# A change to a kernel

A Trainium2 kernel in raw Bass. Each change is traced through the code before it is run; then its result is given, and at the end why.

## The inputs

From the reference program:

~~~python
kernel_name = 'mk_seq_postln_d2_jaxref_r8_d93e1b'
~~~

The reference program's inputs, by name, type and shape:

~~~text
L0_attn_hidden_states: float32 [4, 256, 256]
L0_attn_Wq_a: float32 [256, 192]
L0_attn_q_norm_w: float32 [192]
L0_attn_Wq_b: float32 [192, 3072]
L0_attn_Wk_rope: float32 [256, 64]
L0_attn_Wkv_a: float32 [256, 64]
L0_attn_kv_norm_w: float32 [64]
L0_attn_Wkv_b: float32 [64, 4096]
L0_attn_Wo: float32 [2048, 256]
L0_ffn_gate_w: float32 [16, 256]
L0_ffn_gate_up_proj: float32 [16, 256, 256]
L0_ffn_down_proj: float32 [16, 128, 256]
L1_attn_Wq: float32 [256, 2048]
L1_attn_Wk: float32 [256, 512]
L1_attn_Wv: float32 [256, 512]
L1_attn_Wo: float32 [2048, 256]
L1_attn_bo: float32 [256]
L1_ffn_weight: float32 [256, 256]
L1_ffn_bias: float32 [256]
~~~

## The kernel

This version passes the check below. Parts that the changes do not touch are left out, as marked.

~~~python
from contextlib import ExitStack
import numpy as np
import concourse.bass as bass
from concourse import mybir
F32 = mybir.dt.float32
F32R = mybir.dt.float32r
U32 = mybir.dt.uint32
I32 = mybir.dt.int32
BF16 = mybir.dt.bfloat16
ALU = mybir.AluOpType
ACT = mybir.ActivationFunctionType
AX_X = mybir.AxisListType.X
P = 128
B, T, D = 4, 256, 256
NT = B * T // P
KD = D // P
H = 16
PAIRS = H // 2
NOPE, ROPE, DV = 128, 64, 128
QL, KVL = 192, 64
# ... lines 21 to 23 left out
E, FF = 16, 128
LN_EPS, RMS_EPS = 1e-5, 1e-6
NEG = -1e30
TOP = 2
PER_STEP = 1
ROWS = P // PER_STEP
REGION = B * T
UNITS = E * REGION // ROWS
NB = -(-((TOP * B * T + E * (ROWS - 1)) // ROWS) // PER_STEP) * PER_STEP
STEPS = NB // PER_STEP
REGIONS = E + -(-NB * ROWS // REGION)
# ... lines 35 to 41 stand in the diff
EARLY = 4 * ROPE + QD + KVL + 2
QK_COLS = QL + KVL
VO_COLS = KVL + D
def shape_constants():
    pos = np.arange(T, dtype=np.float32)
    def angles(dim):
# ... lines 48 to 68 left out
    query_rows = parts(np.ascontiguousarray(np.broadcast_to(slopes[:, None], (H, T))))
    query_rows += parts((-slopes[:, None] * pos[None, :]).astype(np.float32))
    alibi_queries = np.stack(query_rows, 0)
    alibi_keys = np.stack([pos] * 3 + [np.ones(T, np.float32)] * 3, 0)
# ... lines 73 to 92 left out
def build(nc, a, out, ctx):
    def sb(name, shape, dt=F32, stack=ctx):
        return stack.enter_context(nc.sbuf_tensor(name, shape, dt))
    def sem(name):
        return ctx.enter_context(nc.semaphore(name))
    def sems(prefix, names):
        return dict(**{n: sem(f"{prefix}_{n}") for n in names.split()})
    x_rows = sb("x_rows", [P, NT, W])
    ident = sb("ident", [P, P])
    ident_bf = sb("ident_bf", [P, P], BF16)
# ... lines 103 to 109 left out
    alibi_keys = sb("alibi_keys", [P, T], BF16)
    alibi_queries = sb("alibi_queries", [P, H, T], BF16)
    moments = sb("moments", [P, NT, 2])
    bn_out = sb("bn_out", [P, NT, 6])
    square_sum = sb("square_sum", [P, 2, NT])
    var_eps = sb("var_eps", [P, 2, NT])
    deviation = sb("deviation", [P, 2, NT])
    inv_dev = sb("inv_dev", [P, 2, NT])
    shift = sb("shift", [P, NT])
    table_probe = sb("table_probe", [P, 20])
# ... lines 120 to 146 left out
    bank = ctx.enter_context(nc.psum_tensor("bank", [P, 8, 512], F32))
# ... lines 148 to 168 left out
    wo_full = sb("wo_full", [P, H, D])
    with ExitStack() as experts:
        gu_all = sb("gu_all", [P, E, KD, 2 * FF], F32, experts)
# ... lines 172 to 177 left out
    sb("under_latents", [P, NT * G * (DV + 1)])
# ... lines 179 to 187 left out
    with ExitStack() as moe:
        sb("under_wq_hi", [P, KD, H * DQ], F32, moe)
        wo1_raw = sb("wo1_raw", [P, H, D], F32, moe)
        dn_all = sb("dn_all", [P, E, D], F32, moe)
        gate_raw = sb("gate_raw", [P, KD, E], F32, moe)
        route = sb("route", [P, ROUTE], F32, moe)
        triangles = sb("triangles", [P, 2, P], BF16, moe)
        p_tok = sb("p_tok", [P, NT, E], F32, moe)
        top8 = sb("top8", [P, NT, 8], F32, moe)
# ... lines 197 to 207 stand in the diff
        p_top = sb("p_top", [P, NT, TOP], F32, moe)
        count_at = sb("count_at", [P, E], F32, moe)
        count = sb("count", [P, 1], F32, moe)
        valid = sb("valid", [P, PER_STEP], BF16, moe)
        reached = sb("reached", [P, PER_STEP, NB], BF16, moe)
        block_raw = sb("block_raw", [P, NB], F32, moe)
        block_f = sb("block_f", [P, NB], F32, moe)
        block_at = sb("block_at", [P, NB], I32, moe)
        block_expert = sb("block_expert", [P, NB], I32, moe)
        beyond = sb("beyond", [P, NB], F32, moe)
        row_expert = sb("row_expert", [P, STEPS], F32, moe)
        dest = sb("dest", [P, STEPS], U32, moe)
        with ExitStack() as ffn:
            ffn_w = sb("ffn_w", [P, 2, D], F32, ffn)
            ffn_bw = sb("ffn_bw", [P, 2, D], F32, ffn)
            fw_hi = sb("fw_hi", [P, KD, D], F32R, ffn)
            fw_lo = sb("fw_lo", [P, KD, D], F32R, ffn)
        wkv_raw = sb("wkv_raw", [P, 2, KD, G * DQ], F32, moe)
    x_tok = x_rows[:, :, 0:D]
# ... lines 227 to 234 left out
    key_part = q_sum[:, 1, :].rearrange("p (t f) -> p t f", f=ROPE)
    wa_hi, wa_lo = wa_parts[:, 0], wa_parts[:, 1]
    squares = probs[:].rearrange("p a h n -> p (a h n)").rearrange("p (t n) -> p t n", n=QL)
    xT_raw = x_rows[:].rearrange("p t d -> p (t d)")[:, 0:KD * B * T].rearrange("p (k n) -> p k n", k=KD)
    wk_raw, wv_raw = wkv_raw[:, 0], wkv_raw[:, 1]
    expert_ids, region_at, of_expert = (route[:, i * E:i * E + E] for i in range(3))
# ... lines 241 to 246 stand in the diff
    slots = nc.dram_tensor("slots", (REGIONS * REGION, W), F32, kind="Internal").ap()
    y_rows = nc.dram_tensor("y_rows", (TOP * (B * T + KINDS * REGION), D), F32, kind="Internal").ap()
    x_dram = a["x"].rearrange("b (j p) d -> p (b j) d", p=P)
    out_dram = out.rearrange("b (j p) d -> p (b j) d", p=P)
    x_or_expert_in = [sem(f"x_or_expert_in{b}") for b in range(B)]
    wqk_in = [sem(f"wqk_in{j}") for j in range(2)]
    xg_in = [sem(f"xg_in{j}") for j in range(XG)]
    y_out = [sem(f"y_out{j}") for j in range(4)]
    y_back = [sem(f"y_back{b}") for b in range(B)]
    ld = sems("load", "ident_in early_in tables_in bf_in cleared alibi_in wa_in rope_in wvo_in x_in gate_in wkv1_in wq1_in wo1_in ffn_in "
              "dn_in route_in unused_in scattered stored")
    su = sems("setup", "wa_hi wa_lo tok_done key_raw_done q_squared rms_step rms_var rms_sqrt key_steps "
              "latents lat_done latT_hi_done latT_lo_done q_scaled keyT_done keysT_copied fold_done "
              "fold_scaled fold_T_done fold_q_copied fold_o_done fold_o_copied rope_cols warmed")
# ... lines 261 to 267 stand in the diff
              "k_hi k_lo v_done v_copied ones")
    ff = sems("ffn", "abs_done halved bwT_done bw_hi bw_lo")
    at0 = sems("a0", "w_hi_done w_lo_done q_done cos_done sin_done q_ready scores_done exp_done inv_ready ctx_done "
               "ctx_copied max_step max_ready probs_ready probsT_done probsT_copied")
    at1 = sems("a1", "q_done swap_done cos_done sin_done q_summed q_hi q_ready scores_done capped masked exp_done "
               "ctx_done ctx_norm ctxT_done c_hi c_lo out_done")
    dve_step = sem("dve_step")
# ... lines 275 to 278 left out
    def var_of(norm, b):
        return var_order.index((norm, b)) + 1
    def root_of(norm, b):
        return root_order.index((norm, b)) + 1
    def parts_of(norm, b):
        return B * norm + b + 1
    def new_rows(norm, b):
        return NT * norm + 2 * b + 2
# ... lines 287 to 289 left out
    CTX, QRY = 6, 7
# ... lines 291 to 297 left out
    def x_bank(norm, b):
        return 4 if norm == 1 and b == 0 else MORE
# ... lines 300 to 319 left out
    def fold_bank(s):
        return s % 2
    def turned_bank(s):
        return 2 + s % 2
    def fold_o_bank(c):
        return (2, 3, 0, 1)[c]
    def xT_bank(b):
        return 4 + b
    def steps(eng, body):
        def pair(p, odd, first, more):
            for b in range(B):
                body(p, b, 4 * p + b, (lambda k, b=b: not first or b >= k), True, more, odd)
        pair(0, 0, True, True)
        with eng.Fori(0, PAIRS // 2 - 1) as two:
            pair(2 * two + 1, 1, False, True)
            pair(2 * two + 2, 0, False, True)
# ... lines 336 to 338 left out
    def half_of(odd):
        return slice(2 * P * odd, 2 * P * odd + 2 * P)
# ... lines 341 to 346 left out
    def three_pass(eng, dst, s_hi, s_lo, m_hi, m_lo, start, stop):
        eng.matmul(dst, s_hi, m_hi, start=start, stop=False, skip_group_check=True)
        eng.matmul(dst, s_hi, m_lo, start=False, stop=False, skip_group_check=True)
        return eng.matmul(dst, s_lo, m_hi, start=False, stop=stop, skip_group_check=True)
    def pe_turn(eng, dst, b):
        for k in range(KD):
            for j in range(2):
# ... lines 354 to 361 stand in the diff
        eng.wait_ge(mo["xT_copied"], b + 1)
        x = xT_f32[:, b % 2, :].rearrange("p (k t) -> p k t", k=KD)
        for j in range(2):
            for k in range(KD):
# ... lines 366 to 382 stand in the diff
            eng.wait_ge(at0["ctx_copied"], 4 * (PAIRS - 1) + b + 1)
            if t >= 4:
                eng.wait_ge(ln["y_read"], t - 3)
            for i in range(PAIRS):
                mm = eng.matmul(bank[:, t % 4, 0:D], ctxT0[:, i, t * P:t * P + P], wo_full[:, i, :],
                                start=i == 0, stop=i == PAIRS - 1, skip_group_check=True)
                if i == PAIRS - 1:
                    mm.then_inc(ln["y_done"], 1)
                if i == 1 and t >= 3 and t % 2:
                    pe_transpose_x(eng, b - 1)
                if i == 4 and t >= 3 and t % 2:
                    pe_logits(eng, b - 1)
# ... lines 395 to 400 stand in the diff
    def pe_queries(eng, at, p, b, odd=0):
        m = 4 * p + b
        if b == 0:
            eng.wait_ge(at["w_hi_done"], p + 1)
            eng.wait_ge(at["w_lo_done"], p + 1)
        if not (isinstance(p, int) and m < 3):
            eng.wait_ge(at["sin_done"], m)
        some = slice(T * b, T * b + T)
        for h in range(2):
            dst, head = bank[:, query_bank(p, b), h * T:h * T + T], slice(2 * P * odd + h * P, 2 * P * odd + h * P + P)
            three_pass(eng, dst, w_hi[:, 0, head], w_lo[:, 0, head], latT_hi[:, 0, some], latT_lo[:, 0, some],
                       True, False)
            eng.matmul(dst, w_hi[:, 1, head], latT_hi[:, 1, some], start=False, stop=False, skip_group_check=True)
            mm = eng.matmul(dst, w_lo[:, 1, head], latT_hi[:, 1, some], start=False, stop=True, skip_group_check=True)
        mm.then_inc(at["q_done"], 1)
    def pe_attention0(eng, at):
        def body(p, b, n, lag, own, more, odd):
            if own:
# ... lines 419 to 421 left out
                for h in range(2):
                    dst = bank[:, 2 * (b % 2) + h, :]
                    q = qT[:, h, T * b:T * b + T]
                    eng.matmul(dst[:, 0:T], q[:, P:T], keysT[:, 0, T * b:T * b + T],
                               start=True, stop=False, skip_group_check=True)
                    eng.matmul(dst[:, T:T + P], q[:, 0:P], keysT[:, 0, T * b:T * b + P],
                               start=False, stop=False, skip_group_check=True)
# ... lines 429 to 433 left out
            if lag(2):
# ... lines 435 to 439 left out
                for h in range(2):
                    pt = probsT[:, b % 2, h, :]
                    dst = bank[64 * h:64 * h + 64, CTX, 0:T]
# ... lines 443 to 446 left out
            if lag(1):
# ... lines 448 to 450 left out
                for h in range(2):
                    pr = probs[:, (b - 1) % 2, h, :]
                    dst = probsT_bank[:, h, :]
# ... lines 454 to 458 left out
    def pe_turn_x(eng, norm, b):
        eng.wait_ge(ln["x_new"], new_rows(norm, b))
# ... lines 461 to 469 left out
        pe_turn(eng, bank[:, x_bank(norm, b), :], b).then_inc(ln["xT_done"], 1)
    def pe_keys1(eng, b, j):
        eng.wait_ge(ln["xT_hi_done"], parts_of(1, b))
        eng.wait_ge(ln["xT_lo_done"], parts_of(1, b))
# ... lines 474 to 495 left out
    def pe_queries1(eng, m):
        b, p = divmod(m, PAIRS)
        if p == 0:
            eng.wait_ge(ln["xT_hi_done"], parts_of(1, b))
            eng.wait_ge(ln["xT_lo_done"], parts_of(1, b))
# ... lines 501 to 511 left out
    def pe_scores1(eng, n):
# ... lines 513 to 517 left out
        for tile in range(2):
            dst = bank[:, tile, 0:(2 - tile) * T]
# ... lines 520 to 525 left out
    def pe_context1(eng, n):
# ... lines 527 to 536 left out
        for h in range(2):
            dst = [bank[:, 4 + h, tile * (DV + 1):(tile + 1) * (DV + 1)] for tile in range(2)]
            eng.matmul(dst[0], e[:, h * T:h * T + P], values[0], start=True, stop=True, skip_group_check=True)
            eng.matmul(dst[1], e[:, h * T + P:h * T + T], values[0], start=True, stop=False, skip_group_check=True)
            mm = eng.matmul(dst[1], e[:, 2 * T + h * P:2 * T + h * P + P], values[1], start=False, stop=True,
                            skip_group_check=True)
# ... lines 543 to 553 left out
    def pe_out1(eng, n):
# ... lines 555 to 559 left out
        elif p == 0:
            eng.wait_ge(n2["y_read"], b)
# ... lines 562 to 568 left out
    def pe_ffn(eng, b):
        eng.wait_ge(ln["xT_hi_done"], parts_of(2, b))
        eng.wait_ge(ln["xT_lo_done"], parts_of(2, b))
# ... lines 572 to 639 left out
    def _(pe):
        def project_tokens(b):
            pe.wait_ge(ln["xT_hi_done"], b + 1)
            pe.wait_ge(ln["xT_lo_done"], b + 1)
# ... lines 644 to 648 left out
        def project_queries(j):
            half = slice(512 * j, 512 * j + 512)
# ... lines 651 to 655 left out
        def fold_queries(s):
            if s >= 2:
                pe.wait_ge(su["fold_scaled"], 2 * (s - 1))
            for i in range(2):
                for h in range(2):
                    raw_h = wqk_raw[:, 4 * s + 2 * i + h, :]
                    mm = pe.matmul(bank[64 * h:64 * h + 64, fold_bank(s), i * QD:i * QD + QL], raw_h[:, QL:QK_COLS],
                                   raw_h[:, 0:QL], start=True, stop=True, skip_group_check=True)
            mm.then_inc(su["fold_done"], 1)
        def turn_fold(s):
# ... lines 666 to 668 left out
            for k in range(2):
                for i in range(2):
                    c = (2 * k + i) * P
                    mm = pe.transpose(bank[:, turned_bank(s), c:c + P], fold_T[:, s % 2, i, k * P:k * P + P], ident[:])
            mm.then_inc(su["fold_T_done"], 1)
        def turn_keys(j):
# ... lines 675 to 686 stand in the diff
            project_tokens(b)
        pe.wait_ge(wqk_in[0], 16)
        pe.wait_ge(su["key_raw_done"], 1)
        fold_queries(0)
        pe.wait_ge(wqk_in[1], 16)
        fold_queries(1)
# ... lines 693 to 711 left out
        for c in range(4):
            if c == 2:
                pe.wait_ge(su["keysT_copied"], 2)
            for i in range(2):
                for h in range(2):
                    raw_h = wvo_raw[:, 4 * c + 2 * i + h, :]
                    mm = pe.matmul(bank[64 * h:64 * h + 64, fold_o_bank(c), i * D:i * D + D],
                                   raw_h[:, 0:KVL], raw_h[:, KVL:VO_COLS], start=True, stop=True, skip_group_check=True)
            mm.then_inc(su["fold_o_done"], 1)
        pe.wait_ge(su["fold_o_copied"], 4)
# ... lines 722 to 729 stand in the diff
            pe.matmul(bank[:, 1, 0:PER_STEP], earlier, one.broadcast_to([P, PER_STEP]), start=c == 0, stop=False,
                      skip_group_check=True)
        for c in range(PER_STEP):
            one = valid[:, c:c + 1]
            mm = pe.matmul(bank[:, 1, c:PER_STEP], ident_bf[:], one.broadcast_to([P, PER_STEP - c]), start=False,
                           stop=c == PER_STEP - 1, skip_group_check=True)
        mm.then_inc(mo["table_sums"], 1)
        pe.wait_ge(mo["table_steps"], 2)
        for c in range(PER_STEP):
# ... lines 739 to 745 stand in the diff
                pe.wait_ge(mo["xgT_copied"], k - 1)
            for c in range(KD):
                mm = pe.transpose(bank[:, turned(k), c * P:c * P + P], xg[:, k % XG, c * P:c * P + P], ident[:])
            mm.then_inc(mo["xgT_done"], 1)
        def up(k, experts):
            if k < E and k * PER_STEP < E:
# ... lines 752 to 756 left out
            for c in range(KD):
                for i, e in enumerate(experts):
                    rows = slice(ROWS * i, ROWS * i + ROWS)
                    mm = pe.matmul(bank[rows, up_bank(k), 0:2 * FF], xgT[:, k % 2, c, rows],
                                   gu_all[:, bass.ds(e, 1), c, :].rearrange("p e f -> p (e f)"),
                                   start=c == 0, stop=c == KD - 1, skip_group_check=True)
            mm.then_inc(mo["up_done"], 1)
        def turn_act(k):
# ... lines 765 to 767 left out
            pe.transpose(bank[:, actT_bank(k), 0:P], act_tok[:, k % 2, :], ident[:]).then_inc(mo["actT_done"], 1)
        def down(k, experts):
# ... lines 770 to 772 left out
            for i, e in enumerate(experts):
                rows = slice(ROWS * i, ROWS * i + ROWS)
                mm = pe.matmul(bank[rows, down_bank(k), 0:D], actT[:, k % 2, rows],
                               dn_all[:, bass.ds(e, 1), :].rearrange("p e f -> p (e f)"), start=True, stop=True,
                               skip_group_check=True)
# ... lines 778 to 782 left out
        for i in range(STEPS + 2):
            if i < STEPS:
                experts_of[i] = [pe.value_load(block_expert[0:1, m:m + 1], min_val=0, max_val=E - 1)
                                 for m in range(PER_STEP * i, PER_STEP * i + PER_STEP)]
            if i + 1 < STEPS:
                turn_block(i + 1)
            if i < STEPS:
                up(i, experts_of[i])
            if 1 <= i <= STEPS:
                turn_act(i - 1)
            if i >= 2:
# ... lines 794 to 800 stand in the diff
    def act_first_norm(act):
        def routed(b):
            act.wait_ge(ln["xT_done"], b + 1)
            if b >= 2:
                act.wait_ge(mo["logits_done"], b - 1)
            act.activation(xT_f32[:, b % 2, :], bank[:, xT_bank(b), :], ACT.Copy).then_inc(mo["xT_copied"], 1)
            act_sigmoid(act, b)
        for b in range(B):
# ... lines 809 to 817 stand in the diff
    def act_sigmoid(act, b):
        act.wait_ge(mo["logits_done"], b + 1)
        act.activation(p_tok[:, 2 * b:2 * b + 2, :], bank[:, xT_bank(b), 0:2 * E].rearrange("p (t e) -> p t e", t=2),
                       ACT.Sigmoid).then_inc(mo["sigmoid_done"], 1)
    def act_split_w(act, at, p, odd=0):
# ... lines 823 to 826 left out
    def act_attention0(act, at):
        def body(p, b, n, lag, own, more, odd):
            par = b % 2
            if own:
# ... lines 831 to 835 left out
                for h in range(2):
                    for tile, c0, c1 in ((0, 0, T), (1, T, T + P)):
                        i = 2 * tile + h
                        ins = act.activation(probs[:, par, h, c0:c1], bank[:, 2 * par + h, c0:c1], ACT.Exp,
                                             bias=neg_max[:, par, i:i + 1], scale=q_scale[:, b, tile:tile + 1],
# ... lines 841 to 846 left out
                act.activation(probsT[:, (b - 1) % 2, :, :], probsT_bank, ACT.Copy).then_inc(at["probsT_copied"], 1)
            if lag(2):
                p2, b2 = back(p, b, 2)
                act.wait_ge(at["ctx_done"], n - 1)
                act.activation(ctxT0[:, p2, T * b2:T * b2 + T], bank[:, CTX, 0:T],
# ... lines 852 to 860 stand in the diff
                       ACT.Copy).then_inc(ln["xT_hi_done"], 1)
    def act_swap_halves(act, to, of):
        act.activation(to[0:64], of[64:P], ACT.Copy)
        return act.activation(to[64:P], of[0:64], ACT.Copy)
    def act_swap_keys(act, b, j):
# ... lines 866 to 887 left out
    def act_last_step(act, b):
        act.wait_ge(n3["shift_ready"], b + 1)
        for t in (2 * b, 2 * b + 1):
            act.activation(x_tok[:, t, :], x_tok[:, t, :], ACT.Identity, bias=shift[:, t:t + 1],
                           scale=inv_dev[:, 0, t:t + 1]).then_inc(n3["x_new"], 1)
# ... lines 893 to 987 left out
    def _(act):
        act.wait_ge(ld["wa_in"], 16)
        act.activation(wa_hi, wa_raw[:], ACT.Copy).then_inc(su["wa_hi"], 1)
        for b in range(B):
            act.wait_ge(x_or_expert_in[b], 16)
            act.activation(xT_hi[:, :, T * b:T * b + T], xT_raw[:, :, T * b:T * b + T],
                           ACT.Copy).then_inc(ln["xT_hi_done"], 1)
# ... lines 995 to 1017 left out
        act.activation(deviation[:], var_eps[:], ACT.Sqrt).then_inc(su["rms_sqrt"], 1)
# ... lines 1019 to 1055 left out
        for k in range(STEPS):
# ... lines 1057 to 1059 left out
            if k == 2:
                act.wait_ge(ld["wq1_in"], 16)
                act.wait_ge(ln["y_done"], NT)
            if 2 <= k < 2 + PAIRS:
                act.activation(chunk(wq_hi, k - 2), chunk(wq_full, k - 2), ACT.Copy).then_inc(kv["w_hi"], 1)
        load_table(act, 2 * B + 8, ACT.Sqrt)
        act_layer1(act)
    def dve_binarise(dve, counted):
        def step(ins):
            dve.wait_ge(dve_step, counted(ins))
        dve.wait_ge(ff["abs_done"], 2)
        step(dve.tensor_scalar(square_sum[:, 1, 0:2], square_sum[:, 0, 0:2], 1.0 / D, None, ALU.mult))
        step(dve.tensor_scalar(ffn_bw[:], ffn_w[:], 0.0, 2.0, ALU.is_ge, ALU.mult))
        for o in range(2):
            step(dve.tensor_scalar(ffn_bw[:, o, :], ffn_bw[:, o, :], 1.0, square_sum[:, 1, o:o + 1],
                                   ALU.subtract, ALU.mult))
# ... lines 1076 to 1102 stand in the diff
        dve.wait_ge(dve_step, counted(dve.reciprocal(inv_dev[:, 0, two], deviation[:, 0, two])))
    def dve_normalise(dve, counted, norm, b):
        dve_inverse(dve, counted, norm, b)
        for t in (2 * b, 2 * b + 1):
            dve.tensor_scalar(x_tok[:, t, :], x_tok[:, t, :], moments[:, t, 0:1], inv_dev[:, 0, t:t + 1],
                              ALU.subtract, ALU.mult).then_inc(ln["x_new"], 1)
    def dve_layer1(dve, counted, n_step):
        def add_expert(b, i):
            if i == 0:
                dve.wait_ge(y_back[b], 16)
            else:
                dve.wait_ge(dve_step, n_step[0])
            for t in (2 * b, 2 * b + 1):
                counted(dve.scalar_tensor_tensor(out=x_tok[:, t, :], in0=yg[:, t, i, :], scalar=p_top[:, t, i:i + 1],
                                                 in1=x_tok[:, t, :], op0=ALU.mult, op1=ALU.add))
        def add_y(b):
            dve.wait_ge(n2["rows_added"], b + 1)
            dve.wait_ge(at1["out_done"], PAIRS * b + PAIRS)
            xb = x_tok[:, 2 * b:2 * b + 2, :]
            dve.tensor_tensor(xb, bank[:, Y1, :].rearrange("p (t n) -> p t n", t=2), xb, ALU.add).then_inc(n2["y_read"], 1)
        def add_z(b):
            dve.wait_ge(n3["rows_added"], b + 1)
            dve.wait_ge(n3["z_done"], b + 1)
            xb = x_tok[:, 2 * b:2 * b + 2, :]
            dve.tensor_tensor(xb, bank[:, MORE, :].rearrange("p (t n) -> p t n", t=2), xb, ALU.add).then_inc(n3["z_read"], 1)
        def statistics(norm, b):
            if norm == 1:
                dve.wait_ge(dve_step, n_step[0])
            elif norm == 2:
                dve.wait_ge(n2["y_read"], b + 1)
# ... lines 1133 to 1137 left out
        def shift_of(b):
            two = slice(2 * b, 2 * b + 2)
            dve_inverse(dve, counted, 3, b)
            dve.scalar_tensor_tensor(out=shift[:, two], in0=moments[:, two, 0], scalar=-1.0, in1=inv_dev[:, 0, two],
                                     op0=ALU.mult, op1=ALU.mult).then_inc(n3["shift_ready"], 1)
        def x_lo(norm, b):
            dve.wait_ge(ln["xT_hi_done"], parts_of(norm, b))
            dve.tensor_tensor(x1[:, b, 1, :, :], bank[:, x_bank(norm, b), :].rearrange("p (k t) -> p k t", k=KD),
                              raw(x1[:, b, 0, :, :]), ALU.subtract).then_inc(ln["xT_lo_done"], 1)
        def keys_cos(b, j):
# ... lines 1148 to 1150 left out
            dve.tensor_tensor(pair_view(k_sum[:]), pair_view(bank[:, k_bank(b, j), :]), cos_rows(1),
                              ALU.mult).then_inc(kv["cos_done"], 1)
        def keys_sin(b, j):
            sw = pair_view(k_swapped[:])
            dve.wait_ge(kv["swap_done"], 2 * b + j + 1)
            dve.tensor_tensor(sw, sw, sin_rows(), ALU.mult).then_inc(kv["sin_done"], 1)
        def keys_sum(b, j):
            dve.wait_ge(kv["sin_done"], 2 * b + j + 1)
            dve.wait_ge(kv["cos_done"], 2 * b + j + 1)
            dve.tensor_tensor(k_sum[:], k_sum[:], k_swapped[:], ALU.add).then_inc(kv["k_summed"], 1)
# ... lines 1161 to 1164 left out
        def query_cos(m):
# ... lines 1166 to 1168 left out
            dve.tensor_tensor(pair_view(q_sum[:, m % 2, :]), pair_view(bank[:, query_bank1(m), :]), cos_rows(1),
                              ALU.mult).then_inc(at1["cos_done"], 1)
        def query_sum(m):
            dve.wait_ge(at1["cos_done"], m + 1)
            dve.wait_ge(at1["sin_done"], m + 1)
            dve.tensor_tensor(q_sum[:, m % 2, :], q_sum[:, m % 2, :], swapped[:, m % 2, :],
                              ALU.add).then_inc(at1["q_summed"], 1)
# ... lines 1176 to 1179 left out
        def context_norm(n):
# ... lines 1181 to 1184 left out
            dve.wait_ge(dve_step, counted(dve.reciprocal(inv, ctx_banks[:, :, :, DV])))
            dve.tensor_tensor(ctx_tok[:], ctx_banks[:, :, :, 0:DV], inv.unsqueeze(3).broadcast_to([P, 2, 2, DV]),
                              ALU.mult).then_inc(at1["ctx_norm"], 1)
# ... lines 1188 to 1294 left out
    def y_tiles(b):
        return bank[:, 2 * (b % 2):2 * (b % 2) + 2, 0:D]
    def split_w_low(eng, at, p, odd=0):
# ... lines 1298 to 1304 left out
    def dve_cos(dve, at, p, b):
        m = 4 * p + b
        dve.wait_ge(at["q_done"], m + 1)
        dve.tensor_tensor(qT[:, :, T * b:T * b + T], pair_view(bank[:, query_bank(p, b), :]), cos_rows(0),
                          ALU.mult).then_inc(at["cos_done"], 1)
        if not (isinstance(p, int) and m < 2):
            dve.wait_ge(at["q_ready"], m - 1)
        for to, of in ((64, 96), (96, 64)):
            ins = dve.tensor_tensor(pair_view(swapped[to:to + 32, b % 2, :]),
# ... lines 1314 to 1316 left out
    def dve_attention0(dve, at):
        def body(p, b, n, lag, own, more, odd):
            par = b % 2
            if own:
                dve.wait_ge(at["scores_done"], n + 1)
                sc = scores_of(par)
                dve.tensor_reduce(row_max[:, par, 0:2], sc[:, :, 0:T], AX_X, ALU.max).then_inc(at["max_step"], 1)
                dve.tensor_reduce(row_max[:, par, 2:4], sc[:, :, T:T + P], AX_X, ALU.max).then_inc(at["max_step"], 1)
                dve.wait_ge(at["max_step"], 2 * n + 2)
                dve.tensor_tensor(neg_max[:, par, :].rearrange("p (t h) -> p t h", t=2),
                                  row_max[:, par, :].rearrange("p (t h) -> p t h", t=2),
                                  q_minus[:, b, :].unsqueeze(2).broadcast_to([P, 2, 2]),
                                  ALU.mult).then_inc(at["max_ready"], 1)
# ... lines 1330 to 1339 left out
    def _(dve):
        dve.wait_ge(su["wa_hi"], 1)
        dve.tensor_tensor(wa_lo, wa_raw[:], raw(wa_hi), ALU.subtract).then_inc(su["wa_lo"], 1)
        for b in range(B):
            dve.wait_ge(ln["xT_hi_done"], b + 1)
            sl = (slice(None), slice(None), slice(T * b, T * b + T))
            dve.tensor_tensor(xT_lo[sl], xT_raw[sl], raw(xT_hi[sl]), ALU.subtract).then_inc(ln["xT_lo_done"], 1)
        def fold_scale(s):
# ... lines 1348 to 1351 left out
            dst = fold_T[:, s % 2, :, :]
            dve.tensor_tensor(dst[:, :, 0:P], src[:, :, 0:P], qn_rows[:, 0:P].unsqueeze(1).broadcast_to([P, 2, P]),
                              ALU.mult).then_inc(su["fold_scaled"], 1)
            dve.tensor_tensor(dst[:, :, P:QD].rearrange("p i (c n) -> p i c n", c=2),
                              src[:, :, P:QL].unsqueeze(2).broadcast_to([P, 2, 2, QR]),
                              qn_rows[:, P:QL].unsqueeze(1).unsqueeze(1).broadcast_to([P, 2, 2, QR]),
                              ALU.mult).then_inc(su["fold_scaled"], 1)
# ... lines 1359 to 1369 left out
        dve.tensor_tensor(key_sq, key_raw[:, :, 0:KVL], key_raw[:, :, 0:KVL], ALU.mult).then_inc(su["rms_step"], 1)
        fold_scale(1)
        dve.wait_ge(su["rms_step"], 1)
        dve.tensor_reduce(square_sum[:, 1, :], key_sq, AX_X, ALU.add).then_inc(su["rms_step"], 1)
        fold_scale(2)
        dve.wait_ge(su["rms_step"], 2)
        dve.wait_ge(su["q_squared"], NT)
        for i, n in enumerate((QL, KVL)):
            dve.tensor_scalar(var_eps[:, i, :], square_sum[:, i, :], 1.0 / n, RMS_EPS, ALU.mult,
                              ALU.add).then_inc(su["rms_var"], 1)
# ... lines 1380 to 1382 left out
        dve.reciprocal(inv_dev[:], deviation[:]).then_inc(su["rms_step"], 1)
        dve.wait_ge(su["rms_step"], 3)
        lat = key_tok[:, :, 0:KVL]
        dve.tensor_tensor(lat, key_raw[:, :, 0:KVL], inv_dev[:, 1, :].unsqueeze(2).broadcast_to([P, NT, KVL]),
                          ALU.mult).then_inc(su["rms_step"], 1)
        scale = (NOPE + ROPE) ** -0.5
        inv = inv_dev[:, 0, :].rearrange("p (b t) -> p b t", t=2)
        dve.tensor_scalar(q_scale[:], inv, scale, None, ALU.mult).then_inc(su["q_scaled"], 1)
        dve.tensor_scalar(q_minus[:], inv, -scale, None, ALU.mult).then_inc(su["q_scaled"], 1)
        dve.wait_ge(su["rms_step"], 4)
        dve.tensor_tensor(lat, lat, kvn_rows.unsqueeze(1).broadcast_to([P, NT, KVL]),
                          ALU.mult).then_inc(su["latents"], 1)
# ... lines 1395 to 1401 left out
        def counted(ins):
            n_step[0] += 1
            ins.then_inc(dve_step, 1)
            return n_step[0]
        def step(ins):
            dve.wait_ge(dve_step, counted(ins))
        def each(x, n):
            return x.unsqueeze(1).unsqueeze(1).broadcast_to([P, 2, TOP, n])
        def pick(b):
            two, tiles = slice(2 * b, 2 * b + 2), (2 * b, 2 * b + 1)
            dve.wait_ge(mo["sigmoid_done"], b + 1)
            for t in tiles:
# ... lines 1414 to 1437 stand in the diff
            step(dve.reciprocal(inv, total))
            step(dve.tensor_tensor(top_p[:], top8[:, :, 0:TOP], inv.unsqueeze(2).broadcast_to([P, NT, TOP]), ALU.mult))
            step(dve.tensor_reduce(best, top_p[:], AX_X, ALU.add))
            step(dve.reciprocal(p_sum[:, 3, :], best))
            step(dve.tensor_tensor(p_top[:], top_p[:], p_sum[:, 3, :].unsqueeze(2).broadcast_to([P, NT, TOP]), ALU.mult))
# ... lines 1443 to 1449 stand in the diff
        step(dve.tensor_reduce(count[:], count_at[:], AX_X, ALU.add))
        dve.tensor_tensor(valid[:], count[:].broadcast_to([P, PER_STEP]), least_count,
                          ALU.is_gt).then_inc(mo["table_steps"], 1)
        dve.wait_ge(mo["table_sums"], 2)
        dve.tensor_tensor(reached[:], block_ids.unsqueeze(1).broadcast_to([P, PER_STEP, NB]),
                          bank[:, 1, 0:PER_STEP].unsqueeze(2).broadcast_to([P, PER_STEP, NB]),
                          ALU.is_ge).then_inc(mo["table_steps"], 1)
        dve.wait_ge(mo["table_sums"], 3)
        step(dve.tensor_copy(block_raw[:], bank[:, 2, 0:NB]))
        step(dve.tensor_scalar(beyond[:], block_raw[:], float(UNITS), None, ALU.is_ge))
        step(dve.tensor_tensor(beyond[:], beyond[:], block_ids, ALU.mult))
        step(dve.tensor_tensor(block_f[:], beyond[:], block_raw[:], ALU.add))
        dve.tensor_copy(block_at[:], block_f[:]).then_inc(mo["table_steps"], 1)
        step(dve.tensor_scalar(block_raw[:], block_raw[:], float(UNITS - 1), None, ALU.min))
        step(dve.tensor_copy(block_expert[:], block_raw[:]))
        dve.tensor_scalar(block_expert[:], block_expert[:], (UNITS // E).bit_length() - 1, None,
                          ALU.logical_shift_right).then_inc(mo["table_steps"], 1)
        dve.wait_ge(mo["table_steps"], 4)
        for i in range(PER_STEP):
            rows = slice(ROWS * i, ROWS * i + ROWS)
            step(dve.tensor_copy(row_expert[rows, :],
                                 block_expert[rows, :].rearrange("p (s i) -> p s i", i=PER_STEP)[:, :, i]))
        weights()
        def gate_block(k):
# ... lines 1474 to 1476 left out
            dve.tensor_tensor(act_tok[:, k % 2, :], gated[:, k % 2, :], bank[:, up_bank(k), FF:2 * FF],
                              ALU.mult).then_inc(mo["act_ready"], 1)
# ... lines 1479 to 1483 left out
        def copy_y(k):
# ... lines 1485 to 1487 left out
            dve.tensor_copy(y_slot[:, k % 4, :], bank[:, down_bank(k), 0:D]).then_inc(mo["y_copied"], 1)
        def find_rows(k):
            dve.wait_ge(xg_in[k % XG], 16 * PER_STEP * (k // XG + 1))
            dve.scalar_tensor_tensor(out=dest[:, k:k + 1], in0=xg[:, k % XG, D:D + 1], scalar=row_expert[:, k:k + 1],
                                     in1=xg[:, k % XG, D + 2:D + 3], op0=ALU.not_equal,
                                     op1=ALU.add).then_inc(mo["dest_ready"], 1)
# ... lines 1494 to 1502 left out
    def pool_sin(pool, at, p, b):
# ... lines 1504 to 1507 left out
        pool.tensor_tensor(q, q, pair_view(swapped[:, b % 2, :]), ALU.add).then_inc(at["q_ready"], 1)
    def pool_normalise(pool, at, n, par):
        pool.wait_ge(at["inv_ready"], n + 1)
        for tile, c0, c1 in ((0, 0, T), (1, T, T + P)):
            some = probs[:, par, :, c0:c1]
            inv = inv_sum[:, par, 2 * tile:2 * tile + 2].unsqueeze(2).broadcast_to([P, 2, c1 - c0])
            ins = pool.tensor_tensor(some, some, inv, ALU.mult)
# ... lines 1515 to 1524 left out
    def pool_layer1(pool):
        def sin_queries(m):
            pool.wait_ge(at1["swap_done"], m + 1)
            sw = pair_view(swapped[:, m % 2, :])
            pool.tensor_tensor(sw, sw, sin_rows(), ALU.mult).then_inc(at1["sin_done"], 1)
        def sin_keys(b, j):
            pool.wait_ge(kv["swap_done"], 2 * b + j + 1)
            sw = pair_view(k_swapped[:])
            pool.tensor_tensor(sw, sw, sin_rows(), ALU.mult).then_inc(kv["sin_done"], 1)
        def add_mask(n):
            e = exps[:, n % 2, :]
            first = pair_view(e[:, 0:2 * T])[:, :, 0:P]
            pool.wait_ge(at1["capped"], n + 1)
            pool.tensor_tensor(first, first, maskT.rearrange("p (h n) -> p h n", h=2), ALU.add)
            pool.tensor_tensor(e[:, 2 * T:3 * T], e[:, 2 * T:3 * T], maskT, ALU.add).then_inc(at1["masked"], 1)
        def add_rows(norm, following, b, rows):
            pool.wait_ge(ln["x_new"], new_rows(norm, b))
            pool.wait_ge(ln["xT_done"], parts_of(norm, b))
            xb = x_tok[:, 2 * b:2 * b + 2, :]
            pool.tensor_tensor(xb, xb, rows.unsqueeze(1).broadcast_to([P, 2, D]),
                               ALU.add).then_inc(following["rows_added"], 1)
# ... lines 1546 to 1571 left out
    def _(pool):
        pool.memset(alibi_keys[:], 0.0).then_inc(ld["cleared"], 1)
        pool.memset(alibi_queries[:], 0.0).then_inc(ld["cleared"], 1)
        pool.wait_ge(x_or_expert_in[B - 1], 16)
        pool.dma_start(ident_bf[:], a["c_ident"]).then_inc(ld["bf_in"], 16)
        pool.dma_start(mask_bf[:], a["c_mask"]).then_inc(ld["bf_in"], 16)
        pool.wait_ge(ld["cleared"], 2)
        pool.wait_ge(su["warmed"], 1)
        pool.dma_start(alibi_queries[0:6], a["c_alibi_queries"]).then_inc(ld["alibi_in"], 16)
        pool.dma_start(alibi_keys[0:6], a["c_alibi_keys"]).then_inc(ld["alibi_in"], 16)
# ... lines 1582 to 1589 left out
        pool.tensor_tensor(kt, kr, table(key_cos, 0, ROPE), ALU.mult).then_inc(su["key_steps"], 1)
        pool.tensor_tensor(kp[:, :, :, 0:half], kr[:, :, :, half:ROPE], table(key_sin, 0, half),
                           ALU.mult).then_inc(su["key_steps"], 1)
        pool.tensor_tensor(kp[:, :, :, half:ROPE], kr[:, :, :, 0:half], table(key_sin, half, ROPE),
                           ALU.mult).then_inc(su["key_steps"], 1)
        pool.wait_ge(ld["rope_in"], 16)
        def rope_weights(h0, h1):
            for k in range(2):
                src = rope_raw[:, k, :].rearrange("p (h f) -> p h f", h=H)[:, h0:h1]
                dst = wq_full[:, k, :].rearrange("p (h f) -> p h f", h=H)[:, h0:h1, KVL:P]
                pool.tensor_scalar(dst, src, qn_cols[:, k:k + 1], None, ALU.mult).then_inc(su["rope_cols"], 1)
        rope_weights(0, 2)
        pool.wait_ge(su["key_steps"], 3)
        pool.tensor_tensor(kt, kt, kp, ALU.add).then_inc(su["key_steps"], 1)
# ... lines 1604 to 1612 left out
        pool.dma_start(triangles[:], a["c_triangles"].rearrange("p (i n) -> p i n", i=2)).then_inc(ld["alibi_in"], 16)
        pool_attention0(pool, at0)
        pool.wait_ge(ld["unused_in"], 16 * REGIONS)
        pool.wait_ge(mo["row_ids"], 1)
        for b in range(B):
            pool.wait_ge(mo["slots_ready"], b + 1)
# ... lines 1619 to 1638 left out
    def _(sp):
# ... lines 1640 to 1645 left out
        sp.dma_start(ident[:], a["c_ident"]).then_inc(ld["ident_in"], 16)
# ... lines 1647 to 1650 left out
        sp.wait_ge(ln["xT_lo_done"], B)
        sp.dma_start(x_tok, x_dram).then_inc(ld["x_in"], 16)
# ... lines 1653 to 1658 left out
        for i in range(REGIONS):
            sp.dma_start(slots[i * REGION:(i + 1) * REGION, :], a["c_unused"][i % 4 if i < E else 4 + i % 2]).then_inc(ld["unused_in"], 16)
# ... lines 1661 to 1667 left out
        sp.wait_ge(ln["y_done"], NT)
        sp.wait_ge(ld["scattered"], 16 * NT * TOP)
# ... lines 1670 to 1681 left out
        for b in range(B):
            rows = y_rows[TOP * T * b:TOP * T * b + TOP * T, :]
            sp.dma_start(yg[:, 2 * b:2 * b + 2, :, :],
                         rows.rearrange("(t p i) d -> p t i d", p=P, i=TOP)).then_inc(y_back[b], 16)
        sp.wait_ge(kv["kv_lo"], 2)
        sp.dma_start(ffn_w[:], a["ffn_w"].rearrange("(o p) n -> p o n", p=P)).then_inc(ld["ffn_in"], 16)
        for b in range(B):
            sp.wait_ge(n3["x_new"], 2 * b + 2)
            sp.dma_start(out_dram[:, 2 * b:2 * b + 2, :], x_tok[:, 2 * b:2 * b + 2, :]).then_inc(ld["stored"], 16)
# ... lines 1691 to 1736 left out
~~~

## The check

Each version is built for the chip and then run in the instruction-level simulator with its race detector on. The run must end, and the outputs must be finite and agree with the reference within bounds. A version can fail by a data race, a semaphore race, a deadlock, NaN or inf, wrong values, a read of memory that it has not written, or a refusal by the build. The simulator fills memory that was never written with NaN and refuses most reads of bytes that still belong to an earlier tile. The race detector takes semaphore waits and drains, with what follows from them, as order. Queue order serves between TensorE's matmuls and transposes, except in the row-tile case below; on another engine it does not order a compute instruction's write after an earlier compute instruction's read, whatever the distance. It also counts as data races, when nothing orders them, two engines on one PSUM bank and 32-partition quadrant, reads included; two matmuls from different row tiles of one tiling mode into one bank and quadrant; and two Pool instructions in which different Q7 cores both read or both write the same 16 partitions, the cores being counted from each operand's start partition. A wait on an engine's compute instruction covers its earlier compute instructions. Most reads of SBUF or PSUM bytes last written under another tensor's name are refused, padding included.

## Change 1, to the kernel above

~~~diff
--- before.py
+++ after.py
@@ -35,7 +35,7 @@
 W = D + 3
 KINDS = 6
 XG = 6
-WARM = (20, 50, 18)
+WARM = (20, 50, 18, 14)
 ROUTE = 3 * E + PER_STEP + NB + NT
 PROJ = QL + KVL + ROPE
 QD = 2 * P
@@ -197,11 +197,8 @@
         idx8 = sb("idx8", [P, NT, 8], U32, moe)
         chosen = sb("chosen", [P, NT, TOP, E], F32, moe)
         marks = sb("marks", [P, NT, E], BF16, moe)
-        marks2 = sb("marks2", [P, E], BF16, moe)
-        marks_so_far = sb("marks_so_far", [P, B + 1, E], BF16, moe)
-        address = sb("address", [P, 2, E], F32, moe)
+        region_bf = sb("region_bf", [P, E], BF16, moe)
         chosen_at = sb("chosen_at", [P, 2, TOP, E], F32, moe)
-        slot_f = sb("slot_f", [P, NT, TOP], F32, moe)
         slot = sb("slot", [P, NT, TOP], U32, moe)
         p_sum = sb("p_sum", [P, 4, NT], F32, moe)
         top_p = sb("top_p", [P, NT, TOP], F32, moe)
@@ -241,6 +238,7 @@
     least_count, block_ids = route[:, 3 * E:3 * E + PER_STEP], route[:, 3 * E + PER_STEP:ROUTE - NT]
     row_ids = route[:, ROUTE - NT:ROUTE]
     earlier, ones_bf = triangles[:, 0, :], triangles[:, 1, :]
+    eps = table_probe[:, 19:20]
     idx_f = x_rows[:, :, D:D + TOP]
     xT_f32 = q_sum
     wk_hi, wk_lo = w_hi, w_lo
@@ -261,7 +259,7 @@
     ln = sems("norm", "xT_done xT_hi_done xT_lo_done y_done y_read var_ready sqrt_done x_new")
     n2 = sems("norm2", "rows_added y_read")
     n3 = sems("norm3", "rows_added z_done z_read shift_ready x_new")
-    mo = sems("moe", "xT_copied row_ids logits_done sigmoid_done marked prefix_done slots_ready "
+    mo = sems("moe", "xT_copied region_ready row_ids logits_done sigmoid_done marked prefix_done slots_ready "
               "table_sums table_steps "
               "xgT_done xgT_copied up_done silu_done act_ready actT_done actT_copied down_done y_copied dest_ready")
     kv = sems("kv1", "kv_hi kv_lo w_hi w_lo k_done swap_done cos_done sin_done k_summed "
@@ -354,8 +352,12 @@
                 mm = eng.transpose(dst[:, k * T + j * P:k * T + j * P + P], x_tok[:, 2 * b + j, k * P:k * P + P], ident[:])
         return mm
     def pe_transpose_x(eng, b):
-        eng.wait_ge(ln["x_new"], 2 * b + 2)
-        pe_turn(eng, bank[:, xT_bank(b), :], b).then_inc(ln["xT_done"], 1)
+        for j in range(2):
+            eng.wait_ge(ln["x_new"], 2 * b + j + 1)
+            for k in range(KD):
+                mm = eng.transpose(bank[:, xT_bank(b), k * T + j * P:k * T + j * P + P],
+                                   x_tok[:, 2 * b + j, k * P:k * P + P], ident[:])
+        mm.then_inc(ln["xT_done"], 1)
     def pe_logits(eng, b):
         if b == 0:
             eng.wait_ge(ld["gate_in"], 16)
@@ -366,17 +368,30 @@
                 mm = eng.matmul(bank[:, xT_bank(b), j * E:j * E + E], x[:, k, j * P:j * P + P], gate_raw[:, k, :],
                                 start=k == 0, stop=k == KD - 1, skip_group_check=True)
         mm.then_inc(mo["logits_done"], 1)
+        if b == 0:
+            eng.wait_ge(mo["region_ready"], 1)
+        else:
+            eng.wait_ge(mo["marked"], b)
+        dst = bank[:, xT_bank(b), 4 * E:6 * E]
+        eng.matmul(dst, ident_bf[:], region_bf[:].unsqueeze(1).broadcast_to([P, 2, E]), start=True, stop=False,
+                   skip_group_check=True)
+        for t in range(2 * b):
+            if b == 1 and t == 0:
+                eng.wait_ge(ld["alibi_in"], 48)
+            eng.matmul(dst, ones_bf, marks[:, t:t + 1, :].broadcast_to([P, 2, E]), start=False, stop=False,
+                       skip_group_check=True)
     def pe_prefix(eng, b):
-        eng.wait_ge(mo["marked"], 2 * b + 1)
+        eng.wait_ge(mo["marked"], b + 1)
         if b == 0:
             eng.wait_ge(ld["alibi_in"], 48)
         dst = bank[:, xT_bank(b), 4 * E:6 * E]
-        eng.matmul(dst, earlier, marks[:, 2 * b:2 * b + 2, :], start=True, stop=False, skip_group_check=True)
-        if b:
-            eng.matmul(dst, ones_bf, marks_so_far[:, b:b + 1, :].broadcast_to([P, 2, E]), start=False, stop=False,
-                       skip_group_check=True)
+        eng.matmul(dst, earlier, marks[:, 2 * b:2 * b + 2, :], start=False, stop=False, skip_group_check=True)
         eng.matmul(dst[:, E:2 * E], ones_bf, marks[:, 2 * b, :], start=False, stop=True,
                    skip_group_check=True).then_inc(mo["prefix_done"], 1)
+    def keep_busy(pe, n):
+        for i in range(n):
+            mm = pe.matmul(bank[:, 7, 0:T], alibi_keys[:, 0:P], alibi_keys[:], start=True, stop=True)
+        return mm
     def pe_project_out0(eng):
         for t in range(NT):
             b = t // 2
@@ -395,6 +410,7 @@
                 if i == 4 and t >= 4 and t % 2 == 0:
                     pe_prefix(eng, b - 2)
         pe_prefix(eng, B - 2)
+        keep_busy(eng, WARM[3])
         pe_transpose_x(eng, B - 1)
         pe_logits(eng, B - 1)
         pe_prefix(eng, B - 1)
@@ -675,12 +691,8 @@
             for t in range(4 * j, 4 * j + 4):
                 mm = pe.transpose(bank[:, j, (t % 4) * P:(t % 4) * P + P], key_tok[:, t, :], ident[:])
             mm.then_inc(su["keyT_done"], 1)
-        def keep_busy(n):
-            for i in range(n):
-                mm = pe.matmul(bank[:, 7, 0:T], alibi_keys[:, 0:P], alibi_keys[:], start=True, stop=True)
-            return mm
         pe.wait_ge(ld["cleared"], 1)
-        keep_busy(WARM[0]).then_inc(su["warmed"], 1)
+        keep_busy(pe, WARM[0]).then_inc(su["warmed"], 1)
         pe.wait_ge(su["wa_hi"], 1)
         pe.wait_ge(su["wa_lo"], 1)
         for b in range(B):
@@ -722,8 +734,9 @@
         pe.wait_ge(ld["bf_in"], 32)
         pe_attention0(pe, at0)
         pe_project_out0(pe)
-        pe.wait_ge(mo["marked"], 2 * B)
-        pe.matmul(bank[:, 0, 0:E], ones_bf, marks_so_far[:, B, :], start=True, stop=True).then_inc(mo["table_sums"], 1)
+        for t in range(NT):
+            mm = pe.matmul(bank[:, 0, 0:E], ones_bf, marks[:, t, :], start=t == 0, stop=t == NT - 1)
+        mm.then_inc(mo["table_sums"], 1)
         pe.wait_ge(mo["table_steps"], 1)
         for c in range(PER_STEP):
             one = valid[:, c:c + 1]
@@ -739,7 +752,7 @@
             mm = pe.matmul(bank[:, 2, 0:NB], ones_bf, reached[:, c, :], start=c == 0, stop=c == PER_STEP - 1,
                            skip_group_check=True)
         mm.then_inc(mo["table_sums"], 1)
-        keep_busy(WARM[1])
+        keep_busy(pe, WARM[1])
         def turn_block(k):
             pe.wait_ge(xg_in[k % XG], 16 * PER_STEP * (k // XG + 1))
             if k >= 2:
@@ -794,7 +807,7 @@
                 down(i - 2, experts_of.pop(i - 2))
         pe.wait_ge(mo["y_copied"], STEPS)
         pe.wait_ge(y_back[0], 16)
-        keep_busy(WARM[2])
+        keep_busy(pe, WARM[2])
         pe_layer1(pe)
     def load_table(act, i, function):
         act.activation(table_probe[:, i:i + 1], ident[:, 0:1], function)
@@ -809,9 +822,9 @@
             if b >= 1:
                 routed(b - 1)
             load_table(act, 2 * b + 1, ACT.Sqrt)
-            act.wait_ge(ln["var_ready"], b + 1)
-            act.activation(deviation[:, 0, 2 * b:2 * b + 2], var_eps[:, 0, 2 * b:2 * b + 2],
-                           ACT.Sqrt).then_inc(ln["sqrt_done"], 1)
+            act.wait_ge(ln["var_ready"], 2 * b + 2)
+            act.activation(deviation[:, 0, 2 * b:2 * b + 2], moments[:, 2 * b:2 * b + 2, 1], ACT.Sqrt,
+                           bias=eps).then_inc(ln["sqrt_done"], 1)
             load_table(act, 2 * b + 2, ACT.Sigmoid)
         routed(B - 1)
         load_table(act, 2 * B + 1, ACT.Silu)
@@ -852,9 +865,9 @@
                                ACT.Copy).then_inc(at["ctx_copied"], 1)
         steps(act, body)
     def act_root(act, norm, b):
-        act.wait_ge(ln["var_ready"], var_of(norm, b))
-        act.activation(deviation[:, 0, 2 * b:2 * b + 2], var_eps[:, 0, 2 * b:2 * b + 2],
-                       ACT.Sqrt).then_inc(ln["sqrt_done"], 1)
+        act.wait_ge(ln["var_ready"], 2 * var_of(norm, b))
+        act.activation(deviation[:, 0, 2 * b:2 * b + 2], moments[:, 2 * b:2 * b + 2, 1], ACT.Sqrt,
+                       bias=eps).then_inc(ln["sqrt_done"], 1)
     def act_x_hi(act, norm, b):
         act.wait_ge(ln["xT_done"], parts_of(norm, b))
         act.activation(x1[:, b, 0, :, :], bank[:, x_bank(norm, b), :].rearrange("p (k t) -> p k t", k=KD),
@@ -1076,27 +1089,39 @@
         step(dve.tensor_tensor(ffn_bw[:], ffn_bw[:], ffn_w[:], ALU.subtract))
         dve.tensor_tensor(ffn_bw[:], ffn_bw[:], ffn_w[:], ALU.add).then_inc(ff["halved"], 1)
     def dve_first_norm(dve, counted, pick, place):
+        def add_y(t):
+            dve.wait_ge(ln["y_done"], t + 1)
+            dve.tensor_tensor(x_tok[:, t, :], bank[:, t % 4, 0:D], x_tok[:, t, :], ALU.add).then_inc(ln["y_read"], 1)
+        def tile_moments(t):
+            dve.wait_ge(ln["y_read"], t + 1)
+            dve.wait_ge(dve_step, counted(dve.bn_stats(bn_out[:, t, :], x_tok[:, t, :])))
+            dve.bn_aggr(moments[:, t, :], bn_out[:, t, :]).then_inc(ln["var_ready"], 1)
         for b in range(B):
             two = slice(2 * b, 2 * b + 2)
-            if b >= 1:
+            if b == B - 1:
+                add_y(2 * b)
+                tile_moments(2 * b)
                 pick(b - 1)
-            dve.wait_ge(ln["y_done"], 2 * b + 2)
-            dve.tensor_tensor(x_tok[:, two, :], y_tiles(b), x_tok[:, two, :], ALU.add).then_inc(ln["y_read"], 2)
-            dve.wait_ge(ln["y_read"], 2 * b + 2)
-            dve_statistics(dve, counted, 0, b)
+                add_y(2 * b + 1)
+                place(b - 1)
+                tile_moments(2 * b + 1)
+            else:
+                if b >= 1:
+                    pick(b - 1)
+                dve.wait_ge(ln["y_done"], 2 * b + 2)
+                dve.tensor_tensor(x_tok[:, two, :], y_tiles(b), x_tok[:, two, :], ALU.add).then_inc(ln["y_read"], 2)
+                dve.wait_ge(ln["y_read"], 2 * b + 2)
+                dve_statistics(dve, counted, 0, b)
             dve_normalise(dve, counted, 0, b)
-            if b >= 1:
+            if 1 <= b < B - 1:
                 place(b - 1)
         pick(B - 1)
         place(B - 1)
     def dve_statistics(dve, counted, norm, b):
-        two = slice(2 * b, 2 * b + 2)
         made = [counted(dve.bn_stats(bn_out[:, t, :], x_tok[:, t, :])) for t in (2 * b, 2 * b + 1)]
         for t in (2 * b, 2 * b + 1):
             dve.wait_ge(dve_step, made[t % 2])
-            last = counted(dve.bn_aggr(moments[:, t, :], bn_out[:, t, :]))
-        dve.wait_ge(dve_step, last)
-        dve.tensor_scalar(var_eps[:, 0, two], moments[:, two, 1], LN_EPS, None, ALU.add).then_inc(ln["var_ready"], 1)
+            dve.bn_aggr(moments[:, t, :], bn_out[:, t, :]).then_inc(ln["var_ready"], 1)
     def dve_inverse(dve, counted, norm, b):
         two = slice(2 * b, 2 * b + 2)
         dve.wait_ge(ln["sqrt_done"], root_of(norm, b))
@@ -1414,24 +1439,18 @@
                 step(dve.max(top8[:, t, :], p_tok[:, t, :]))
             for t in tiles:
                 step(dve.max_index(idx8[:, t, :], top8[:, t, :], p_tok[:, t, :]))
-            step(dve.tensor_copy(idx_f[:, two, :], idx8[:, two, 0:TOP]))
             step(dve.tensor_tensor(chosen[:, two, :, :], each(expert_ids, E),
-                                   idx_f[:, two, :].unsqueeze(3).broadcast_to([P, 2, TOP, E]), ALU.is_equal))
+                                   idx8[:, two, 0:TOP].unsqueeze(3).broadcast_to([P, 2, TOP, E]), ALU.is_equal))
             dve.tensor_tensor(marks[:, two, :], chosen[:, two, 0, :], chosen[:, two, 1, :],
                               ALU.add).then_inc(mo["marked"], 1)
-            dve.wait_ge(mo["marked"], 2 * b + 1)
-            step(dve.tensor_tensor(marks2[:], marks[:, 2 * b, :], marks[:, 2 * b + 1, :], ALU.add))
-            dve.tensor_tensor(marks_so_far[:, b + 1, :], marks_so_far[:, b, :], marks2[:],
-                              ALU.add).then_inc(mo["marked"], 1)
+            counted(dve.tensor_copy(idx_f[:, two, :], idx8[:, two, 0:TOP]))
         def place(b):
             two = slice(2 * b, 2 * b + 2)
             dve.wait_ge(mo["prefix_done"], b + 1)
-            step(dve.tensor_tensor(address[:], bank[:, xT_bank(b), 4 * E:6 * E].rearrange("p (t e) -> p t e", t=2),
-                                   region_at.unsqueeze(1).broadcast_to([P, 2, E]), ALU.add))
+            first = bank[:, xT_bank(b), 4 * E:6 * E].rearrange("p (t e) -> p t e", t=2)
             step(dve.tensor_tensor(chosen_at[:], chosen[:, two, :, :],
-                                   address[:].unsqueeze(2).broadcast_to([P, 2, TOP, E]), ALU.mult))
-            step(dve.tensor_reduce(slot_f[:, two, :], chosen_at[:], AX_X, ALU.add))
-            dve.tensor_copy(slot[:, two, :], slot_f[:, two, :]).then_inc(mo["slots_ready"], 1)
+                                   first.unsqueeze(2).broadcast_to([P, 2, TOP, E]), ALU.mult))
+            dve.tensor_reduce(slot[:, two, :], chosen_at[:], AX_X, ALU.max).then_inc(mo["slots_ready"], 1)
         def weights():
             total, inv, best = p_sum[:, 0, :], p_sum[:, 1, :], p_sum[:, 2, :]
             step(dve.tensor_reduce(total, p_tok[:], AX_X, ALU.add))
@@ -1443,7 +1462,8 @@
         dve.wait_ge(ld["x_in"], 16)
         dve.wait_ge(ld["route_in"], 16)
         dve.tensor_copy(x_rows[:, :, D + 2], row_ids).then_inc(mo["row_ids"], 1)
-        step(dve.memset(marks_so_far[:, 0, :], 0.0))
+        dve.tensor_copy(region_bf[:], region_at).then_inc(mo["region_ready"], 1)
+        step(dve.memset(eps, LN_EPS))
         dve_first_norm(dve, counted, pick, place)
         dve.wait_ge(mo["table_sums"], 1)
         step(dve.tensor_tensor(count_at[:], bank[:, 0, 0:E], of_expert, ALU.mult))
~~~

### Trace

1. Hunks in order.
- WARM gains a fourth count, 14.
- Tensors marks2, marks_so_far, address and slot_f go; region_bf [P,16] BF16 arrives.
- eps names table_probe column 19.
- Semaphore mo region_ready is added.
- pe_transpose_x waits on ln x_new per tile and still writes bank xT_bank(b) = 4+b.
- pe_logits gains, after the logits_done increment, a wait (region_ready or marked) and matmuls into columns 64:96 of bank 4+b.
- pe_prefix waits on marked b+1 and continues that group.
- keep_busy moves out; 14 matmuls into bank 7 run before pe_transpose_x(3).
- Table counts come from 8 matmuls over marks into bank 0.
- ACT's Sqrt reads moments with bias eps; var_ready now counts tiles.
- dve_first_norm handles the last batch tile by tile.
- pick increments marked once; place multiplies PSUM directly and reduces by max into slot.
- DVE start-up writes region_bf and eps.

2. pe_transpose_x: for b=0, j=0 waits x_new 1 and j=1 waits 2; for b=3 the waits are 7 and 8. dve_normalise increments x_new once per tile, in tile order. The last transpose carries xT_done, so its count stays b+1. Sound.

3. pe_logits, accesses to bank 4+b. The last logits matmul ends with `mm.then_inc(mo["logits_done"], 1)`. For b=0 the next lines are `eng.wait_ge(mo["region_ready"], 1)` and `eng.matmul(dst, ident_bf[:], region_bf..., start=True, ...)`, with dst = bank[:, 4, 64:96]. Who else touches bank 4 then? ACT runs act_sigmoid(0): `act.wait_ge(mo["logits_done"], b + 1)`, then reads `bank[:, xT_bank(b), 0:2 * E]`, which is bank 4, columns 0:32, all 128 partitions. The question is whether PE's new write is ordered against this read. The read starts once logits_done is 1. PE's new matmul needs only region_ready, which DVE set before dve_first_norm. No wait on sigmoid_done lies between them. ACT's read and PE's write are therefore unordered on the same bank and all four quadrants.

4. Does marked order it for b≥1? For b=1 PE waits marked ≥ 1. In pick, marked is now incremented once per batch, so marked = 1 comes from pick(0), which waited for sigmoid_done ≥ 1, i.e. sigmoid 0. Sigmoid 1 reads bank 5 while PE writes bank 5 columns 64:96. For b=3, marked ≥ 3 comes from pick(2), thus sigmoid 2, and bank 7 is exposed in the same way. Every trip has the conflict. The old code's first write to those columns was in pe_prefix, behind marked 2b+1, which followed pick(b) and hence sigmoid b. The new early start dropped that dependency.

5. Could column disjointness save it? The Trainium skill's page on PSUM states that any two engines on one bank and quadrant collide at disjoint columns as well, with wrong data for the reader, and the check counts it. Columns 0:32 against 64:96 therefore give no shelter. The new start=True clears only has_written bits, not the logits' data; both logits groups are complete, so values are not damaged by the clear itself.

6. Group in columns 64:96: region matmul start=True sets bits on 64:96. Then ones_bf times marks t for t < 2b, then earlier times both tiles, then ones_bf times marks 2b on columns 80:96. The transposes and logits all precede the start. No other start=True goes to bank 4+b before pe_prefix(b): between logits(1) at t=5 and prefix(1) at t=6, PE writes banks 1 and 2 only. For b=3, keep_busy's bank 7 matmuls come before. Sums: region + all earlier marks + in-tile prefix, matching the old address. region_at's values sit in left-out code; multiples of 1024 up to 15360 would be exact in bf16.

7. marks are read by PE at t < 2b under marked ≥ b: tiles 0..2b-1 are written by pick(0..b-1). ones_bf first read at b=1 has `wait_ge(ld["alibi_in"], 48)`. ident_bf is covered by bf_in 32. region_bf is written by DVE under region_ready.

8. Deadlock trace. PE t=3: logits(0) needs region_ready, set early. t=5: logits(1) needs pick(0), which needs sigmoid 0 only. t=7: logits(2) needs marked 2 from pick(1), run by DVE before its y_done 6 wait. DVE b=3: add_y(6) needs y_done 7, pick(2) needs sigmoid 3 from logits(2), add_y(7) needs y_done 8, place(2) needs prefix_done 3, which PE issues after t=7. Then tile moments, normalise, transposes of batch 3 and logits(3) with marked 3. No cycle.

9. keep_busy on bank 7: its attention-time user is query reads by DVE. PE waited on ctx_copied for batch 3, last pair, which lies after those queries' scores. Its operand alibi_keys is complete by then. Closed.

10. ACT Sqrt: eps memset is stepped before dve_first_norm; var_ready 2b+2 comes later on DVE, so eps and both tiles' moments are visible. Column 19 is beyond load_table's printed top index 2·4+8 = 16.

11. pick/place: idx8 U32 against F32 ids converts and is exact for small integers. chosen_at holds one nonzero per choice, so max equals the old sum for non-negative addresses. The idx_f copy has no own wait, but slots_ready on a later DVE instruction covers it before Pool scatters. Table counts: the eight marks are covered by marked 4 in pe_prefix(3), and bank 0 was last read at y tile 4, before marked 4.

12. Weighing: the one fault found is ACT's sigmoid read of bank 4+b against PE's new write to the same bank, in all four batches, unordered on every schedule. It first arises at b=0, before anything wrong could reach an output. The detector is expected to report a PSUM bank conflict, a data race.

Verdict before the run: it fails with a data race (chance of passing: 5 in 100).

### Result

The version failed with a data race.

~~~text
PsumBankConflict: PSUM bank conflict (core 0): Activation READ(bank) and the earlier PE WRITE(bank) both use PSUM bank 4, partitions 0-31, and nothing orders them: the earlier instruction is PE instruction #1018 and engine Activation is only synchronized with PE instructions through #1017.
Prior Instruction I-859 :  PE Matmult wait:S[moe_region_ready]>=1 out=[dt.float32@bank_set+2112:[[4096, 128], [1, 32]]] in=[dt.bfloat16@region_bf_set:[[16, 128], [0, 2], [1, 16]], dt.bfloat16@ident_bf_set:[[128, 128], [1, 128]]] start_tensor_calc=True stop_tensor_calc=False tile_size=(128, 128) tile_position=(0, 0) 
Current Instruction I-4679 : ACT Activation wait:S[moe_logits_done]>=1 out=[dt.float32@p_tok_set:[[128, 128], [1, 32]]] in=[dt.float32@bank_set+2048:[[4096, 128], [1, 32]], 0, 1, 0] func=ActivationFunctionType.Sigmoid  update:S[moe_sigmoid_done]++1
~~~

## Trying a fix

Steps 3 to 5 hold. The message's current instruction I-4679 is the Sigmoid reading `bank_set+2048`, bank 4; prior I-859 is the region matmul writing `+2112`, column 64, behind `moe_region_ready` alone. Every batch needs `sigmoid_done` at b + 1 before that early group starts.

~~~diff
--- before.py
+++ after.py
@@ -369,4 +369,5 @@
                                 start=k == 0, stop=k == KD - 1, skip_group_check=True)
         mm.then_inc(mo["logits_done"], 1)
+        eng.wait_ge(mo["sigmoid_done"], b + 1)
         if b == 0:
             eng.wait_ge(mo["region_ready"], 1)
~~~

Sigmoid b is then finished before any early write into bank 4 + b, in all four batches. No cycle appears: Sigmoid b needs `logits_done` at b + 1, already raised, and roots of batches whose sums PE has issued. The group still starts before `pick(b)` finishes. Hidden risks are the bf16 region values, the uint32 operand, a left-out user of `table_probe` column 19 and the shifted SBUF addresses; none shows a fault in printed lines. Chance of passing: 85 in 100.

The patched version passed the check.

The pass confirms that the early group is now ordered behind Sigmoid b; it was a simulator run, not a chip run. The patch cures the fault. It gives up the overlap of Sigmoid b with the group and the queued PE work behind it. "The group still starts before `pick(b)` finishes" is not assured: `dve.wait_ge(mo["sigmoid_done"], b + 1)` opens `pick(b)` on the same count, and nothing orders the two.

## Why change 1 failed

The rule, in the check and in the Trainium skill's PSUM page, is that two engines may not share a bank and quadrant unordered, even at disjoint columns. Before the change, `pe_prefix` made PE's first write after the logits, behind `marked` ≥ 2b+1, which follows sigmoid b. A chip is exposed as well: by that page a collision raises PSUM_COLLISION and colliding reads mostly return wrong data.

The trace in hindsight. The forecast was right; steps 3 and 5 decided it. The code shows two slips that change no conclusion. Step 7 puts the first read of `ones_bf` at b=1, while `pe_prefix(0)` reads it earlier, at t=4, behind its own `alibi_in` wait. Step 4's "first write to those columns" holds only for writes after the logits, since the transposes of `pe_transpose_x` cover columns 64:96 too. Step 9 leaned on left-out lines for the users of bank 7; step 10 saw only the printed `load_table` calls, and step 6 took `region_at`'s values as likely. The failure settled none of these. The patched version keeps the bf16 region seed in the group, the eps bias, the max reduction into `slot` and the 14 warm matmuls, so the check accepted them there.

To carry over. When a matmul into a PSUM bank is moved earlier, list the other engines that may still be reading or writing any column of that bank and quadrant, and check that the waits left in front of it cover this batch's accesses and not only the previous one's.
